# A change to a kernel

A Trainium2 kernel in raw Bass. Each change is traced through the code before it is run; then its result is given, and at the end why.

## The inputs

The reference program's inputs, by name, type and shape:

~~~text
x: float32 [8, 256, 256]
cond_2048: float32 [8, 512]
mask_BxSx1_fk1: float32 [8, 256, 1]
L0_cond_ln_g: float32 [256]
L0_cond_ln_b: float32 [256]
L0_cond_ada_w: float32 [768, 512]
L0_cond_ada_b: float32 [768]
L0_cond_in_proj_w: float32 [1024, 256]
L0_cond_conv_w: float32 [512, 4]
L0_cond_conv_b: float32 [512]
L0_cond_x_proj_w: float32 [96, 512]
L0_cond_dt_proj_w: float32 [512, 64]
L0_cond_dt_proj_b: float32 [512]
L0_cond_A_log: float32 [512, 16]
L0_cond_D_param: float32 [512]
L0_cond_out_proj_w: float32 [256, 512]
L1_cond_ln_w: float32 [256]
L1_cond_ln_b: float32 [256]
L1_cond_Wq: float32 [256, 256]
L1_cond_bq: float32 [256]
L1_cond_Wk: float32 [256, 256]
L1_cond_bk: float32 [256]
L1_cond_Wv: float32 [256, 256]
L1_cond_bv: float32 [256]
L1_cond_W_emb: float32 [512, 512]
L1_cond_b_emb: float32 [512]
L1_cond_ln2_w: float32 [256]
L1_cond_ln2_b: float32 [256]
L1_cond_W_out: float32 [256, 256]
L1_cond_b_out: float32 [256]
~~~

## The kernel

This version passes the check below. Parts that the changes do not touch are left out, as marked.

~~~python
from contextlib import ExitStack
import concourse.bass as bass
from concourse import mybir
F32 = mybir.dt.float32
BF16 = mybir.dt.bfloat16
ALU = mybir.AluOpType
ACT = mybir.ActivationFunctionType
AX = mybir.AxisListType
P = 128
NB, T, D, DI, N = 8, 256, 256, 512, 16
RANK, TAPS, HEADS = 64, 4, 8
DH = D // HEADS
KC = 512 // P
KD = D // P
DC = DI // P
TC = T // P
NQ = 4
UPC = N // NQ
U = DC * UPC
NU = NQ * T
EPS = 1e-5
BIG = 1e37
# ... lines 23 to 28 left out
LAST_B = NB - 1
NROW = (4 * D + NB * T) // P
COLS = {}
# ... lines 32 to 40 left out
def due(g, slot):
    b, at = divmod(g - slot, U)
    return b if at == 0 and 0 <= b < NB else None
# ... lines 44 to 53 left out
def due_by(g, slot, by):
    if g == U + slot + by:
        return 1
    b = due(g, slot)
    return None if b == 1 else b
# ... lines 59 to 63 left out
def build(nc, a, out):
    ctx = ExitStack()
    with ctx:
# ... lines 67 to 72 left out
        def sem(name):
            return ctx.enter_context(nc.semaphore(name))
# ... lines 75 to 100 left out
        u = sb("u", [P, 2, DC, T])
        zs = sb("zs", [P, 2, TC, DI])
        xdbl = sb("xdbl", [ONES_ROW + 1, T])
        conv = sb("conv", [P, DC, T])
        vln = conv
        dt, dtu = sb("dt", [P, 2, DC, T]), sb("dtu", [P, 2, DC, T])
        Br, Cr = sb("Br", [P, N, T]), sb("Cr", [P, N, T])
        hs = sb("hs", [P, DBUF, NQ, T])
        yg = sb("yg", [P, DC, T])
# ... lines 110 to 114 left out
        xh = sb("xh", [P, TC, D])
# ... lines 116 to 120 left out
        vm = sb("vm", [P, TC, D])
# ... lines 122 to 133 left out
        PX = ps("PX", [P, 2, T])
        PY = ps("PY", [P, 2, T])
        PZ = ps("PZ", [P, 2, T])
        staged = hs[:, 5:10].rearrange("p s n t -> p (s n t)")
        adaT = staged[:, 0:3 * KC * D].rearrange("p (k s e) -> p k s e", k=KC, s=3)
# ... lines 139 to 145 stand in the diff
        s_ld_w = sem("ld_w")
        s_ld_post = sem("ld_post")
        s_pool_const = sem("pool_const")
# ... lines 149 to 151 left out
        s_mod_mm = sem("mod_mm")
# ... lines 153 to 165 left out
        s_xhat_ready = sem("xhat_ready")
        s_xT_mm = sem("xT_mm")
        s_xn_ready = sem("xn_ready")
# ... lines 169 to 174 stand in the diff
        s_xdbl_ready = sem("xdbl_ready")
        s_bc_stored = sem("bc_stored")
        s_dt_mm = sem("dt_mm")
# ... lines 178 to 183 stand in the diff
        s_dt_ready = sem("dt_ready")
        s_da_ready = sem("da_ready")
        s_dbu_first = sem("dbu_first")
# ... lines 187 to 207 left out
        s_v_mm = sem("v_mm")
# ... lines 209 to 213 left out
        s_v_ready = sem("v_ready")
# ... lines 215 to 230 left out
        s_yh_ready = sem("yh_ready")
        s_yT_mm = sem("yT_mm")
# ... lines 233 to 236 left out
        b_loaded, c_loaded = [sem(f"b_loaded{q}") for q in range(UPC)], [sem(f"c_loaded{q}") for q in range(UPC)]
# ... lines 238 to 240 left out
        s_last_yg = sem("last_yg")
# ... lines 242 to 249 left out
        def pcol(name, lo=0, hi=None):
            s, e = COLS[name]
            return par[:, s + lo:(e if hi is None else s + hi)]
# ... lines 253 to 258 left out
        def z_bank(b):
            return ring[:, 0, 2:4, :] if b == LAST_B else PZ
        def v_bank(b):
            return ring[:, 1, 0:2, :] if b == LAST_B else PY
# ... lines 263 to 276 left out
        def _(sp):
# ... lines 278 to 282 left out
            def broadcast_b(b, q):
                if b >= 1:
                    sp.wait_ge(s_dbu_ready, U * b - UPC + q)
                sp.dma_start(Br[:, NQ * q:NQ * q + NQ],
                             bc_dram[b % 2, NQ * q:NQ * q + NQ].unsqueeze(0).to_broadcast([P, NQ, T])).then_inc(b_loaded[q], 16)
            def broadcast_c(b, q):
                if b >= 1:
                    last = U * b - UPC + q
# ... lines 291 to 297 left out
            def broadcast_bc(b):
# ... lines 299 to 301 left out
                if b == 0:
                    broadcast_b(b, 0)
                    for q in range(1, UPC):
                        broadcast_b(b, q)
                        broadcast_c(b, q - 1)
                    broadcast_c(b, UPC - 1)
                else:
                    for q in range(UPC):
                        broadcast_b(b, q)
                    for q in range(UPC):
# ... lines 312 to 319 left out
                sp.dma_start(out[b].rearrange("(c p) d -> p c d", p=P), fin[:, :, :]).then_inc(s_out_stored, 16)
            def load_seg(tile, src, seg, n, sem):
                sp.dma_start(tile, src[:, seg:seg + n].rearrange("(k p) e -> p k e", p=P)).then_inc(sem, 16)
# ... lines 323 to 330 stand in the diff
            sp.dma_start(wxp[:, :, :], a["xp_wT"].rearrange("(k p) e -> p k e", p=P)).then_inc(s_ld_w, 16)
            sp.dma_start(wdt[0:RANK, :], a["dt_wT"]).then_inc(s_ld_w, 16)
            sp.dma_start(wdt[ONES_ROW:ONES_ROW + 1, :], a["dt_b"].unsqueeze(0)).then_inc(s_ld_w, 16)
            load_x(1)
            sp.dma_start(gb8[:, :], a["ada_b"][2 * D:3 * D].unsqueeze(0).to_broadcast([NB, D])).then_inc(s_ld_emb, 16)
            load_seg(adaT[:, :, 2], a["ada_wT"], 2 * D, D, s_ld_emb)
            load_seg(embT[:, :, 0], a["W_emb"], 0, D, s_ld_emb)
            load_seg(embT[:, :, 1], a["W_emb"], D, D, s_ld_emb)
# ... lines 339 to 345 left out
            for at, n, lo in ((0, 4 * D, 0), (4 * D, NB * T, 4 * D // P)):
                sp.dma_start(rows_dram[:, at:at + n].rearrange("s (p k) -> p s k", p=P),
                             parts[:, :, lo:lo + n // P]).then_inc(s_split_stored, 16)
# ... lines 349 to 372 left out
        def _(pool):
# ... lines 374 to 386 left out
            def rstd(ready, b, mv, ve, rs, nb, ve_sem, rs_sem, nbp_sem):
                pool.wait_ge(ready, 2 * TC * (b + 1))
                nc.gpsimd.tensor_scalar(ve[:, :], mv[:, :, 1], EPS, None, ALU.add).then_inc(ve_sem, 1)
# ... lines 390 to 392 left out
                nc.gpsimd.tensor_tensor(nb[:, :], mv[:, :, 0], rs[:, :], ALU.mult).then_inc(nbp_sem, 1)
                pool.wait_ge(nbp_sem, b + 1)
                nc.gpsimd.tensor_scalar(nb[:, :], nb[:, :], -1.0, None, ALU.mult).then_inc(rs_sem, 1)
            def rstd0(b):
                if b >= 1:
# ... lines 398 to 403 stand in the diff
                    s_dt_sum, 1)
                pool.wait_ge(s_dt_sum, 2 * b + h + 1)
                nc.gpsimd.tensor_tensor(dtu[:, b % 2, half], dt[:, b % 2, half], u[:, b % 2, half],
                                        ALU.mult).then_inc(s_dtu_ready, 1)
                pool.wait_ge(s_dtu_ready, 2 * b + h + 1)
                nc.gpsimd.memset(dt[:, b % 2, half, 0:1], BIG).then_inc(s_dt_ready, 1)
# ... lines 410 to 414 left out
            def inputs_of(b, i):
                g, dc, q = U * b + i, i // UPC, i % UPC
# ... lines 417 to 424 stand in the diff
                    pool.wait_ge(b_loaded[q], 16 * (b + 1))
                if g >= DBUF:
                    pool.wait_ge(s_y_acc, sums_until(g - DBUF))
                nc.gpsimd.tensor_tensor(
                    hs[:, g % DBUF], dtu[:, b % 2, dc, :].unsqueeze(1).to_broadcast([P, NQ, T]),
                    Br[:, NQ * q:NQ * q + NQ, :], ALU.mult).then_inc(s_dbu_ready, 1)
            def states_times_c(b, i):
                g, q = U * b + i, i % UPC
                pool.wait_ge(s_scan_done, g + 1)
                if i < 2 * UPC:
                    pool.wait_ge(c_loaded[q], 16 * (b + 1))
                nc.gpsimd.tensor_tensor(hs[:, g % DBUF], hs[:, g % DBUF], Cr[:, NQ * q:NQ * q + NQ, :],
                                        ALU.mult).then_inc(s_hc_pool, 1)
            def residual(b):
                pool.wait_ge(s_gated, b + 1)
                nc.gpsimd.tensor_tensor(x1[:, b % 2], x1[:, b % 2], xg[:, b % XBUF], ALU.add).then_inc(s_x1_ready, 1)
# ... lines 441 to 444 left out
            def rstd2(b):
                if b >= 1:
                    pool.wait_ge(s_yh_ready, TC * b)
                rstd(s_st2_ready, b, mv2, ve2, rs2, nb2, s_ve2_ready, s_rs2_ready, s_nbp2)
            for g in range(FIRST, LAST):
                if 0 <= g < NB * U:
                    inputs_of(g // U, g % U)
                if 0 <= g - BEHIND < NB * U and by_pool(g - BEHIND):
                    states_times_c((g - BEHIND) // U, (g - BEHIND) % U)
                for slot, step in ((-17, rstd0), (-1, softplus_0), (3, softplus_1), (26, residual), (28, rstd1),
                                   (40, rstd2)):
                    b = due(g, slot)
                    if b is not None and not (b == LAST_B and slot > 20) and not (b == LAST_B - 1 and step is rstd2):
                        step(b)
            def last_rstd(c, mv, ve, rs, nb, st_sem, rs_sem):
# ... lines 460 to 462 left out
                nc.gpsimd.tensor_tensor(nb[:, c:c + 1], mv[:, c, 0:1], rs[:, c:c + 1], ALU.mult).then_inc(rs_sem, 1)
# ... lines 464 to 467 left out
            pool.wait_ge(s_yh_ready, TC * LAST_B)
# ... lines 469 to 471 left out
        def _(act):
            def setup():
                act.wait_ge(s_ld_par, 32)
                nc.scalar.activation(cT[:, :, :], cT[:, :, :], ACT.Silu).then_inc(s_sc_ready, 1)
                nc.scalar.activation(Aneg[:, :], pcol("A_log"), ACT.Exp).then_inc(s_aexp_ready, 1)
            def normalize(dst, src, rs, nb, ready, cs=range(TC)):
                for c in cs:
                    nc.scalar.activation(dst[:, c, :], src[:, c, :], ACT.Identity, bias=nb[:, c:c + 1],
                                         scale=rs[:, c:c + 1]).then_inc(ready, 1)
# ... lines 481 to 485 left out
            def modulated(b):
# ... lines 487 to 489 left out
                for k in range(KD):
                    nc.scalar.activation(xnT[:, k, :], PX[:, k, :], ACT.Identity, bias=m0b[:, k, b:b + 1],
                                         scale=m0s[:, k, b:b + 1]).then_inc(s_xn_ready, 1)
            def conv_last_tap(b, h):
                act.wait_ge(s_xz_mm, 4 * b + h + 1)
                if b >= 1:
                    act.wait_ge(s_dt_sum, 2 * b - 1 + h)
                for e in range(2):
                    dc = 2 * h + e
                    nc.scalar.activation(conv[:, dc, :], xz_bank(b, h)[:, e, :], ACT.Identity, bias=pcol("conv_b", dc, dc + 1),
                                         scale=pcol("conv_w", TAPS * dc + 3, TAPS * dc + 4)).then_inc(s_conv0_ready, 1)
            def copy_z(b):
# ... lines 502 to 504 left out
                if b >= 2:
                    act.wait_ge(s_ygT_ready, DC * (b - 1))
                nc.scalar.activation(zs[:, b % 2, 0, :], flat(xz_bank(b, 2)), ACT.Copy).then_inc(s_z_ready, 1)
            def silu_z_first(b):
                if b == 0:
                    act.wait_ge(s_xz_mm, 3)
                    nc.scalar.activation(zs[:, 0, 0, :], flat(PZ), ACT.Silu).then_inc(s_z_ready, 2)
                else:
                    act.wait_ge(s_z_ready, 3 * b + 1)
                    nc.scalar.activation(zs[:, b % 2, 0, :], zs[:, b % 2, 0, :], ACT.Silu).then_inc(s_z_ready, 1)
# ... lines 515 to 520 stand in the diff
                    act.wait_ge(s_uD_ready, DC * (b - 1))
                nc.scalar.activation(u[:, b % 2], conv[:, :, :], ACT.Silu).then_inc(s_u_ready, 1)
            def copy_xdbl(b):
                act.wait_ge(s_xp_mm, b + 1)
                if b >= 1:
                    act.wait_ge(s_bc_stored, 16 * b)
                nc.scalar.activation(xdbl[0:ONES_ROW, :], PX[0:ONES_ROW, 0, :], ACT.Copy).then_inc(s_xdbl_ready, 1)
# ... lines 528 to 533 stand in the diff
                nc.scalar.activation(dt[:, b % 2, half], PX[:, :, :], ACT.Relu).then_inc(s_vpos_ready, 1)
                act.wait_ge(s_u_ready, b + 1)
# ... lines 536 to 541 stand in the diff
                nc.scalar.activation(vln[:, half], vln[:, half], ACT.Exp, scale=-1.0).then_inc(s_vexp_ready, 1)
                act.wait_ge(s_vexp_ready, 2 * b + h + 1)
                nc.scalar.activation(vln[:, half], vln[:, half], ACT.Ln, bias=1.0).then_inc(s_vln_ready, 1)
            def skip_term(b, dc):
                if DC * b + dc >= 2:
                    act.wait_ge(s_uD_added, DC * b + dc - 1)
                nc.scalar.activation(uD[:, dc % 2, :], u[:, b % 2, dc, :], ACT.Copy,
# ... lines 549 to 555 stand in the diff
                if g >= 2:
                    if by_pool(g - 2):
                        act.wait_ge(s_scan_done, g - 1)
                    else:
                        act.wait_ge(s_hc_dve, dve_units(g - 1))
                for j in range(NQ):
                    c = N * dc + NQ * q + j
                    ins = nc.scalar.activation(ring[:, g % 2, j, :], dt[:, b % 2, dc, :], ACT.Exp,
                                               scale=Aneg[:, c:c + 1])
                ins.then_inc(s_da_ready, 1)
            def copy_yg(b):
                for h, bank in ((0, z_bank(b)), (1, y_bank(b))):
# ... lines 568 to 571 left out
            def normalize1(b):
                act.wait_ge(s_rs1_ready, 2 * b + 2)
                if b >= 1:
                    act.wait_ge(s_yT_mm, b)
                normalize(xh, x1[:, b % 2], rs1, nb1, s_xh_ready)
            def normalize2(b):
                act.wait_ge(s_rs2_ready, 2 * b + 2)
                act.wait_ge(s_x1T_mm, b + 1)
                normalize(xh, yq, rs2, nb2, s_yh_ready)
            def norm1(b):
# ... lines 582 to 584 left out
                for k in range(KD):
                    nc.scalar.activation(xT_of(b)[:, k, :], z_bank(b)[:, k, :], ACT.Identity, bias=pcol("ln1_b", k, k + 1),
                                         scale=pcol("ln1_w", k, k + 1)).then_inc(s_xT_ready, 1)
            def exp_q(b):
                act.wait_ge(s_qsub_ready, b + 1)
                nc.scalar.activation(qe[:, :, :], qe[:, :, :], ACT.Exp).then_inc(s_qe_ready, 1)
            def exp_k(b):
                act.wait_ge(s_kmax_ready, b + 1)
                for k in range(KD):
                    nc.scalar.activation(ke[:, k, :], k_bank(b)[:, k, :], ACT.Exp, bias=kmax[:, k:k + 1],
                                         accum_out=ksum[:, k:k + 1]).then_inc(s_ke_ready, 1)
            def mask_v(b):
                act.wait_ge(s_v_mm, b + 1)
                for c in range(TC):
                    nc.scalar.activation(vm[:, c, :], v_bank(b)[:, c, :], ACT.Copy,
                                         scale=pcol("mask", TC * b + c, TC * b + c + 1)).then_inc(s_v_ready, 1)
            def copy_qT(b):
                act.wait_ge(s_qT_mm, b + 1)
                nc.scalar.activation(qT[:, :, :], z_bank(b)[:, :, :], ACT.Copy).then_inc(s_qT_ready, 1)
# ... lines 604 to 606 left out
            def silu_h(b):
                act.wait_ge(s_yT_mm, b + 1)
                act.wait_ge(s_emb_ready, 1 + 3 * KD)
                for k in range(KD):
                    nc.scalar.activation(xT_of(b)[:, k, :], z_bank(b)[:, k, :], ACT.Silu, bias=m1b[:, k, b:b + 1],
                                         scale=m1s[:, k, b:b + 1]).then_inc(s_hT_ready, 1)
# ... lines 613 to 615 left out
            def last_normalize2(c):
                act.wait_ge(s_last_rs2, 2 * c + 2)
                act.wait_ge(s_x1T_mm, NB)
                normalize(xhat, yq, rs2, nb2, s_yh_ready, (c,))
            def last_yg(dcs, bank):
                n = len(dcs)
                act.wait_ge(s_last_yback, dcs[-1] + 1)
                act.wait_ge(s_out_mm, LAST_B)
                nc.scalar.activation(yg[:, dcs[0]:dcs[0] + n, :], bank[:, 0:n, :], ACT.Copy).then_inc(s_last_yg, n)
            def last_copy_kT():
                act.wait_ge(s_kT_mm, NB)
# ... lines 627 to 634 stand in the diff
                normalize2(LAST_B - 1)
# ... lines 636 to 642 stand in the diff
                last_normalize2(0)
                last_normalize2(1)
                silu_h(LAST_B)
            def conv_last_tap_0(b):
                conv_last_tap(b, 0)
            def conv_last_tap_1(b):
                conv_last_tap(b, 1)
            def softplus_parts_0(b):
                softplus_parts(b, 0)
            def softplus_parts_1(b):
                softplus_parts(b, 1)
            def silus(b):
# ... lines 655 to 663 stand in the diff
                    silu_h(b - 3)
                nc.scalar.preload_act_table_set("natural_log_exp_and_others")
            setup()
# ... lines 667 to 672 stand in the diff
                        skip_term(b, dc)
                if g == LAST_B * U + 14:
                    last_yg((2,), PX)
                for slot, step in ((-17, normalize0), (-16, modulated), (-15, conv_last_tap_0), (-14, conv_last_tap_1),
# ... lines 677 to 687 stand in the diff
                if (g + 9) % U == 0 and 0 <= (g + 9) // U < NB + 3:
                    silus((g + 9) // U)
            last_steps()
        @block.vector
        def _(dve):
# ... lines 693 to 704 left out
            def conv_taps(b, h):
                dve.wait_ge(s_conv0_ready, DC * b + 2 * h + 2)
                for s in range(1, TAPS):
                    for e in range(2):
                        dc = 2 * h + e
                        if s > 1:
                            dve.wait_ge(s_tap_done, 3 * DC * b + 6 * h + 2 * (s - 2) + e + 1)
                        w = pcol("conv_w", TAPS * dc + 3 - s, TAPS * dc + 4 - s)
# ... lines 713 to 727 stand in the diff
                dve.wait_ge(s_da_ready, g + 1)
                if g == 0:
                    dve.wait_ge(s_dbu_first, 1)
# ... lines 731 to 734 left out
                V.tensor_tensor_scan(driven if by_pool(g) else decays, decays, driven, 0.0, ALU.mult, ALU.add).then_inc(
# ... lines 736 to 739 left out
                if i < 2 * UPC:
                    dve.wait_ge(c_loaded[q], 16 * (b + 1))
                V.tensor_tensor(hs[:, g % DBUF], ring[:, g % 2], Cr[:, NQ * q:NQ * q + NQ, :], ALU.mult).then_inc(s_hc_dve, 1)
            def gate_y(b, dc):
                dve.wait_ge(s_y_acc, U * b + UPC * (dc + 1))
# ... lines 745 to 747 left out
                V.tensor_tensor(ygT[:, :, P * dc:P * dc + P], YT[:, :, :], zs[:, b % 2, :, P * dc:P * dc + P],
                                ALU.mult).then_inc(s_ygT_ready, 1)
            def gate_x(b):
# ... lines 751 to 754 left out
                V.tensor_tensor(x1[:, b % 2], PY[:, :, :], gate[:, b % 2, :].unsqueeze(1).to_broadcast([P, TC, D]),
                                ALU.mult).then_inc(s_gated, 1)
# ... lines 757 to 759 left out
            def max_qk(b):
# ... lines 761 to 769 left out
                if b < LAST_B:
                    dve.wait_ge(s_k_mm, b + 1)
                    V.tensor_reduce(kmax[:, :], PZ[:, :, :], AX.X, ALU.max, negate=True).then_inc(s_kmax_ready, 1)
                if b == LAST_B:
                    dve.wait_ge(s_yh_ready, TC * b)
# ... lines 775 to 781 left out
            def head_blocks(b):
                dve.wait_ge(s_att_mm, b + 1)
                dve.wait_ge(s_krec_ready, b + 1)
                for k in range(KD):
                    V.scalar_tensor_tensor(att[:, k, :], k_bank(b)[:, 0, P * k:P * k + P], rk[:, k:k + 1], blockmask[:, :],
                                           ALU.mult, ALU.mult).then_inc(s_att_ready, 1)
# ... lines 788 to 791 left out
            def normalize_q(b):
# ... lines 793 to 795 left out
                V.tensor_tensor(yq[:, :, :].rearrange("p c (h e) -> p (c h) e", h=HEADS),
                                PY[:, :, :].rearrange("p c (h e) -> p (c h) e", h=HEADS),
                                rq[:, :, :].rearrange("p c h -> p (c h)").unsqueeze(2).to_broadcast(
                                    [P, TC * HEADS, DH]), ALU.mult).then_inc(s_yq_ready, 1)
# ... lines 800 to 802 left out
            def finish(b):
# ... lines 804 to 806 left out
                V.tensor_tensor(fin[:, :, :], PY[:, :, :], x1[:, b % 2], ALU.add).then_inc(s_fin_ready, 1)
            def setup_rows():
                lo, n = COLS["bias_rows"][0], NROW
                V.tensor_scalar(par[:, lo + 4 * D // P:lo + n], par[:, lo + 4 * D // P:lo + n], -1.0, MASKED, ALU.add,
                                ALU.mult).then_inc(s_split_step, 1)
                dve.wait_ge(s_split_step, 1)
                V.tensor_copy(parts[:, 0, :], par[:, lo:lo + n]).then_inc(s_split_step, 1)
                dve.wait_ge(s_split_step, 2)
                V.tensor_tensor(rest[:, :], par[:, lo:lo + n], parts[:, 0, :], ALU.subtract).then_inc(s_split_step, 1)
# ... lines 816 to 821 left out
            def setup():
                dve.wait_ge(s_aexp_ready, 1)
                V.tensor_scalar(Aneg[:, :], Aneg[:, :], -1.0, -1e-30, ALU.mult, ALU.min).then_inc(s_aneg_ready, 1)
                setup_rows()
                dve.wait_ge(s_mod_mm, 1)
                pm = PX[:, 0, 0:2 * KD * NB].rearrange("p (j b) -> p j b", b=NB)
                V.tensor_tensor(mods[:, 0:2 * KD, :], pm, over_batches(pcol("ada_b")), ALU.add).then_inc(s_mod_ready, 1)
                dve.wait_ge(s_mod_ready, 1)
                for k in range(KD):
                    for dst, w in ((m0s, "ln_g"), (m0b, "ln_b")):
                        V.tensor_scalar(dst[:, k, :], mods[:, KD + k, :], 1.0, pcol(w, k, k + 1), ALU.add,
                                        ALU.mult).then_inc(s_mod_ready, 1)
                dve.wait_ge(s_mod_ready, 1 + 2 * KD)
                for k in range(KD):
                    V.tensor_tensor(m0b[:, k, :], m0b[:, k, :], mods[:, k, :], ALU.add).then_inc(s_m0_ready, 2)
            def setup_gate8():
                dve.wait_ge(s_emb_mm, 2)
                V.tensor_tensor(gate8[:, :], PZ[0:NB, 1, :], gb8[:, :], ALU.add).then_inc(s_gate8_ready, 1)
            def add_emb_bias():
                dve.wait_ge(s_emb_mm, 2)
                pm = PZ[:, 0, 0:2 * KD * NB].rearrange("p (j b) -> p j b", b=NB)
                V.tensor_tensor(mods[:, 2 * KD:4 * KD, :], pm, over_batches(pcol("emb_b")),
                                ALU.add).then_inc(s_emb_ready, 1)
                dve.wait_ge(s_emb_ready, 1)
                for k in range(KD):
                    for dst, w in ((m1s, "ln2_w"), (m1b, "ln2_b")):
                        V.tensor_scalar(dst[:, k, :], mods[:, 2 * KD + k, :], 1.0, pcol(w, k, k + 1), ALU.add,
                                        ALU.mult).then_inc(s_emb_ready, 1)
                dve.wait_ge(s_emb_ready, 1 + 2 * KD)
                for k in range(KD):
                    V.tensor_tensor(m1b[:, k, :], m1b[:, k, :], mods[:, 3 * KD + k, :], ALU.add).then_inc(s_emb_ready, 1)
            def last_moments(c, st, mv, ve, src, st_sem):
# ... lines 854 to 857 left out
                V.tensor_scalar(ve[:, c:c + 1], mv[:, c, 1:2], EPS, None, ALU.add).then_inc(st_sem, 1)
                V.tensor_scalar(mv[:, c, 0:1], mv[:, c, 0:1], -1.0, None, ALU.mult).then_inc(st_sem, 1)
            def last_x1(c):
# ... lines 861 to 866 left out
                V.tensor_tensor(x1[:, i, c], last_half(c), gate[:, i, :], ALU.mult).then_inc(s_gated, 1)
                dve.wait_ge(s_gated, LAST_B + c + 1)
                V.tensor_tensor(x1[:, i, c], x1[:, i, c], xg[:, b % XBUF, c], ALU.add).then_inc(s_last_added, 1)
                dve.wait_ge(s_last_added, c + 1)
                last_moments(c, st1, mv1, ve1, x1[:, i], s_last_st1)
            def last_y(c):
                b = LAST_B
                dve.wait_ge(s_y_mm, b + c + 1)
                if c == 0:
                    dve.wait_ge(s_qrec_ready, b + 1)
                    dve.wait_ge(s_qT_mm, b + 1)
                    dve.wait_ge(s_yh_ready, TC * LAST_B)
                V.tensor_tensor(yq[:, c, :].rearrange("p (h e) -> p h e", h=HEADS),
                                last_half(c).rearrange("p (h e) -> p h e", h=HEADS),
                                rq[:, c, :].unsqueeze(2).to_broadcast([P, HEADS, DH]), ALU.mult).then_inc(s_last_added, 1)
                dve.wait_ge(s_last_added, TC + c + 1)
                last_moments(c, st2, mv2, ve2, yq, s_last_st2)
            def last_finish(c):
                i = LAST_B % 2
                dve.wait_ge(s_o_mm, LAST_B + c + 1)
                V.tensor_tensor(x1[:, i, c], last_half(c), x1[:, i, c], ALU.add).then_inc(s_last_out, 1)
            def last_steps():
                gate_y(LAST_B, DC - 1)
                last_x1(0)
                last_x1(1)
                head_blocks(LAST_B - 1)
                normalize_q(LAST_B - 1)
# ... lines 894 to 899 stand in the diff
                finish(LAST_B - 1)
                last_finish(0)
                last_finish(1)
            def conv_taps_0(b):
                conv_taps(b, 0)
            def conv_taps_1(b):
                conv_taps(b, 1)
            for g in range(FIRST, NB * U):
                if g == 0:
# ... lines 909 to 914 stand in the diff
                        gate_y(b, dc)
# ... lines 916 to 922 stand in the diff
                    setup()
                for at, step in ((3, setup_gate8), (8, add_emb_bias)):
                    if g == at:
                        step()
            last_steps()
        @block.tensor
        def _(pe):
            M = nc.tensor.matmul
            def keep_on(n, first=False):
                for i in range(n):
                    M(spare, ones3[:, 0:P], ones3[:, :], start=first and i == 0, stop=False, skip_group_check=True)
            def transposes(dst, src):
                for k in range(2):
# ... lines 936 to 954 stand in the diff
                pe.wait_ge(s_z_ready, 3)
                pe.wait_ge(s_tap_done, 3 * DC)
                for k in range(KC):
                    ins = M(PZ[0:NB, 1, :], cT[:, k, :], adaT[:, k, 2], start=(k == 0), stop=(k == KC - 1))
                ins.then_inc(s_emb_mm, 1)
                pm = PZ[:, 0, 0:2 * KD * NB].rearrange("p (j b) -> p j b", b=NB)
                setup_mods(pm, embT, 0).then_inc(s_emb_mm, 1)
            def transpose_x(b):
# ... lines 963 to 966 left out
                if b >= 1:
                    pe.wait_ge(s_vabs_ready, 2 * b)
                transposes(PX, xhat).then_inc(s_xT_mm, 1)
                if b == 0:
                    keep_on(8)
            def in_proj(b, h):
# ... lines 973 to 979 left out
                elif h == 0:
                    pass
                elif b == 1:
                    if h >= 2:
                        pe.wait_ge(s_tap_done, 3 * DC * b + 6 * (h - 1))
                elif h <= 2:
                    pe.wait_ge(s_tap_done, 3 * DC * b + 6 * h)
                else:
                    pe.wait_ge(s_z_ready, 3 * b + 1)
                if h < 2:
                    for e in range(2):
                        lo = P * (2 * h + e)
                        for k in range(KD):
                            ins = M(xz_bank(b, h)[:, e, :], win[:, k, lo:lo + P], xnT[:, k, :], start=(k == 0),
# ... lines 994 to 1000 left out
                if b == 0 and h == 3:
                    keep_on(12)
# ... lines 1003 to 1013 stand in the diff
            def dt_proj(b, h):
                if h == 0:
                    pe.wait_ge(s_xdbl_ready, b + 1)
                else:
                    pe.wait_ge(s_vabs_ready, 2 * b + 1)
                for e in range(2):
                    lo = P * (2 * h + e)
                    ins = M(PX[:, e, :], wdt[:, lo:lo + P], xdbl[:, :], start=True, stop=True)
                ins.then_inc(s_dt_mm, 1)
                if b == 0:
                    keep_on(8)
            def sum_states(b, i):
                g, dc, q = U * b + i, i // UPC, i % UPC
# ... lines 1027 to 1030 left out
                if q == 0:
                    pe.wait_ge(s_uD_ready, DC * b + dc + 1)
                    if DC * b + dc >= 1:
                        pe.wait_ge(s_ygT_ready, DC * b + dc)
# ... lines 1035 to 1038 left out
                for j in range(NQ):
                    for c in range(TC):
                        ins = M(YT[:, c, :], hs[:, g % DBUF, j, P * c:P * c + P], ident[:, :], is_transpose=True,
                                start=False, stop=(q == UPC - 1 and j == NQ - 1 and c == TC - 1),
                                skip_group_check=True)
                ins.then_inc(s_y_acc, 1)
            def transpose_back(b):
                pe.wait_ge(s_ygT_ready, DC * (b + 1))
# ... lines 1047 to 1049 left out
                elif b < LAST_B:
# ... lines 1051 to 1053 left out
                for h, bank in ((0, z_bank(b)), (1, y_bank(b))):
# ... lines 1055 to 1058 left out
            def out_proj(b):
                if b == 0:
                    pe.wait_ge(s_ld_post, 16 * 6)
                    pe.wait_ge(s_rows_ready, 48)
                pe.wait_ge(s_yg_ready, 2 * (b + 1))
                for c in range(TC):
                    ins = out_half(PY[:, c, :], c)
                ins.then_inc(s_out_mm, 1)
            def last_back(dcs, bank, until):
                pe.wait_ge(s_ygT_ready, DC * LAST_B + until)
# ... lines 1069 to 1081 left out
            def out_half(dst, c):
                for k in range(DC):
                    ins = M(dst, yg[:, k, P * c:P * c + P], wo[:, k, :], start=(k == 0), stop=(k == DC - 1))
                return ins
            def transpose_x1(b):
# ... lines 1087 to 1090 left out
                transposes(PZ, xh).then_inc(s_x1T_mm, 1)
# ... lines 1092 to 1104 left out
            def q_and_k(b):
# ... lines 1106 to 1110 left out
                for h in range(KD):
                    M(PZ[:, h, :], rows3[:, D + P * h:D + P * h + P], ones3[:, :], start=True, stop=False)
                    for k in range(KD):
                        M(PZ[:, h, :], wqkvo[:, 1, k, P * h:P * h + P], xT[:, k, :], start=False, stop=False)
                    ins = M(PZ[:, h, :], ones3[:, 0:P], rows3[:, 4 * D + T * b:4 * D + T * b + T], start=False, stop=True)
                ins.then_inc(s_k_mm, 1)
            def v_rows(b):
                pe.wait_ge(s_qsub_ready, b + 1)
                rows(PY, 2, b).then_inc(s_v_mm, 1)
            def transpose_qk(b):
# ... lines 1121 to 1126 stand in the diff
                for c in range(TC):
                    for h in range(KD):
                        lo = HEADS * c + HEADS // KD * h
                        ins = M(v_bank(b)[:, 0, lo:lo + HEADS // KD] if b == LAST_B else PZ[:, 1, lo:lo + HEADS // KD], qT[:, h, P * c:P * c + P], blockmask[:, 0::DH], start=True,
                                stop=True)
                return ins
            def k_times_v(b):
# ... lines 1134 to 1137 left out
                for h in range(KD):
                    for c in range(TC):
                        ins = M(k_bank(b)[:, 0, P * h:P * h + P], kT[:, c, P * h:P * h + P], vm[:, c, P * h:P * h + P],
                                start=(c == 0), stop=(c == TC - 1))
                ins.then_inc(s_att_mm, 1)
            def q_times_att(b):
                pe.wait_ge(s_att_ready, KD * (b + 1))
                for c in range(TC):
                    for h in range(KD):
                        ins = M(PY[:, c, P * h:P * h + P], qT[:, h, P * c:P * c + P], att[:, h, :], start=True,
                                stop=True)
                ins.then_inc(s_y_mm, 1)
            def transpose_y(b):
                pe.wait_ge(s_yh_ready, TC * (b + 1))
                if b + 1 < LAST_B:
                    pe.wait_ge(s_yg_ready, 2 * b + 3)
                transposes(PZ, xh).then_inc(s_yT_mm, 1)
# ... lines 1155 to 1161 left out
                    ins = nc.tensor.transpose(dst[:, k, P * c:P * c + P], src[:, c, P * k:P * k + P], ident[:, :])
                return ins
            def last_steps():
# ... lines 1165 to 1170 stand in the diff
                k_times_v(b - 1)
                for h in range(KD):
                    M(k[:, h, :], rows3[:, D + P * h:D + P * h + P], ones3[:, :], start=True, stop=False, skip_group_check=True)
# ... lines 1174 to 1184 stand in the diff
                bias_rows(y, 0)
                keep_on(4)
                for j in range(KD):
# ... lines 1188 to 1196 left out
                transposes(PX, ke).then_inc(s_kT_mm, 1)
                for c in range(TC):
                    ins = half_rows(v[:, c, :], 2, b, c)
                ins.then_inc(s_v_mm, 1)
                pe.wait_ge(s_qe_ready, NB)
                transposes(z, qe).then_inc(s_qT_mm, 1)
                pe.wait_ge(s_v_ready, TC * NB)
# ... lines 1204 to 1216 stand in the diff
                turn_half(z, xhat, 0)
                pe.wait_ge(s_yh_ready, TC * b + 2)
                turn_half(z, xhat, 1).then_inc(s_yT_mm, 1)
                for c in range(TC):
                    M(last_half(c), ones3[:, 0:P], rows3[:, 3 * D:4 * D], start=True, stop=False, skip_group_check=True)
                keep_on(6)
# ... lines 1223 to 1229 left out
            def in_proj_0(b):
                in_proj(b, 0)
            def in_proj_1(b):
                in_proj(b, 1)
            def in_proj_2(b):
                in_proj(b, 2)
            def in_proj_3(b):
                in_proj(b, 3)
            def dt_proj_0(b):
                dt_proj(b, 0)
            def dt_proj_1(b):
# ... lines 1241 to 1246 stand in the diff
                        sum_states(summed_after(g) // U, summed_after(g) % U)
# ... lines 1248 to 1259 stand in the diff
                    pe.wait_ge(s_vabs_ready, 2 * NB)
                    last_back((0, 1), PX, 2)
                if g == LAST_B * U + 14:
# ... lines 1263 to 1266 left out
def kernel(x, cond_2048, mask_BxSx1_fk1, L0_cond_ln_g, L0_cond_ln_b, L0_cond_ada_w, L0_cond_ada_b, L0_cond_in_proj_w,
# ... lines 1268 to 1286 left out
    arrays = {
        "x": x, "cT": np.asarray(cond_2048).T, "par": par, "ident": np.eye(P, dtype=np.float32),
        "blockmask": (heads[:, None] == heads[None, :]).astype(np.float32), "ada_wT": np.asarray(L0_cond_ada_w).T,
# ... lines 1290 to 1301 left out
~~~

## The check

Each version is built for the chip and then run in the instruction-level simulator with its race detector on. The run must end, and the outputs must be finite and agree with the reference within bounds. A version can fail by a data race, a semaphore race, a deadlock, NaN or inf, wrong values, a read of memory that it has not written, or a refusal by the build. The simulator fills memory that was never written with NaN and refuses most reads of bytes that still belong to an earlier tile.

## Change 1, to the kernel above

~~~diff
--- before.py
+++ after.py
@@ -139,7 +139,7 @@
         embT = staged[:, 3 * KC * D:5 * KC * D].rearrange("p (k s e) -> p k s e", k=KC, s=2)
         s_ld_par = sem("ld_par")
         s_ld_ident = sem("ld_ident")
-        s_ld_ada = sem("ld_ada")
+        s_ld_ada = [sem(f"ld_ada{i}") for i in range(2)]
         s_ld_emb = sem("ld_emb")
         s_ld_win2 = sem("ld_win2")
         s_ld_win = sem("ld_win")
@@ -169,6 +169,7 @@
         s_xz_mm = sem("xz_mm")
         s_conv0_ready = sem("conv0_ready")
         s_tap_done = sem("tap_done")
+        s_u_first = sem("u_first")
         s_u_ready = sem("u_ready")
         s_z_ready = sem("z_ready")
         s_xp_mm = sem("xp_mm")
@@ -178,6 +179,12 @@
         s_vpos_ready = sem("vpos_ready")
         s_vabs_ready = sem("vabs_ready")
         s_vexp_ready = sem("vexp_ready")
+        s_first_abs = sem("first_abs")
+        s_first_exp = sem("first_exp")
+        s_first_vln = sem("first_vln")
+        s_first_sum = sem("first_sum")
+        s_first_dtu = sem("first_dtu")
+        s_first_dt = sem("first_dt")
         s_vln_ready = sem("vln_ready")
         s_dt_sum = sem("dt_sum")
         s_dtu_ready = sem("dtu_ready")
@@ -323,8 +330,8 @@
             sp.dma_start(cT[:, :, :], a["cT"].rearrange("(k p) b -> p k b", p=P)).then_inc(s_ld_par, 16)
             sp.dma_start(par[:, :], a["par"]).then_inc(s_ld_par, 16)
             load_x(0)
-            load_seg(adaT[:, :, 0], a["ada_wT"], 0, D, s_ld_ada)
-            load_seg(adaT[:, :, 1], a["ada_wT"], D, D, s_ld_ada)
+            load_seg(adaT[:, :, 0], a["ada_wT"], 0, D, s_ld_ada[0])
+            load_seg(adaT[:, :, 1], a["ada_wT"], D, D, s_ld_ada[1])
             sp.dma_start(ident[:, :], a["ident"]).then_inc(s_ld_ident, 16)
             load_seg(win[:, :, 0:DI], a["in_wT"], 0, DI, s_ld_win)
             load_seg(win[:, :, DI:2 * DI], a["in_wT"], DI, DI, s_ld_win2)
@@ -398,6 +405,9 @@
                     pool.wait_ge(s_xhat_ready, TC * b)
                 rstd(s_st0_ready, b, mv0, ve0, rs0, nb0, s_ve0_ready, s_rs0_ready, s_nbp0)
             def softplus_sum(b, h):
+                if (b, h) == (0, 1):
+                    pool.wait_ge(s_dtu_ready, 1)
+                    pool.wait_ge(s_dt_ready, 1)
                 pool.wait_ge(s_vln_ready, 2 * b + h + 1)
                 half = slice(2 * h, 2 * h + 2)
                 nc.gpsimd.tensor_tensor(dt[:, b % 2, half], dt[:, b % 2, half], vln[:, half], ALU.add).then_inc(
@@ -417,8 +427,8 @@
                 if g == 0:
                     return
                 if g == 1:
-                    pool.wait_ge(s_dtu_ready, 1)
-                    pool.wait_ge(s_dt_ready, 1)
+                    pool.wait_ge(s_first_dtu, 1)
+                    pool.wait_ge(s_first_dt, 1)
                 if g == 5:
                     pool.wait_ge(s_emb_mm, 2)
                 if dc == 0:
@@ -515,6 +525,10 @@
             def silu_z_second(b):
                 act.wait_ge(s_xz_mm, 4 * b + 4)
                 nc.scalar.activation(zs[:, b % 2, 1, :], flat(xz_bank(b, 3)), ACT.Silu).then_inc(s_z_ready, 1)
+            def silu_u_half(h):
+                act.wait_ge(s_tap_done, 6 * (h + 1))
+                half = slice(2 * h, 2 * h + 2)
+                nc.scalar.activation(u[:, 0, half], conv[:, half], ACT.Silu).then_inc((s_u_first, s_u_ready)[h], 1)
             def silu_u(b):
                 act.wait_ge(s_tap_done, 3 * DC * (b + 1))
                 if b >= 2:
@@ -528,6 +542,9 @@
             def softplus_parts(b, h):
                 half = slice(2 * h, 2 * h + 2)
                 act.wait_ge(s_dt_mm, 2 * b + h + 1)
+                if (b, h) == (0, 0):
+                    softplus_first()
+                    return
                 if b >= 2:
                     act.wait_ge(s_da_ready, U * (b - 1))
                     act.wait_ge(s_dtu_ready, 2 * (b - 1))
@@ -536,6 +553,21 @@
                 nc.scalar.activation(vln[:, half], PX[:, :, :], ACT.Abs).then_inc(s_vabs_ready, 1)
                 if (b, h) != (0, 1):
                     softplus_log(b, h)
+            def softplus_first():
+                act.wait_ge(s_u_ready, 1)
+                nc.scalar.activation(dt[:, 0, 0], PX[:, 0, :], ACT.Relu)
+                nc.scalar.activation(vln[:, 0], PX[:, 0, :], ACT.Abs).then_inc(s_first_abs, 1)
+                act.wait_ge(s_first_abs, 1)
+                nc.scalar.activation(vln[:, 0], vln[:, 0], ACT.Exp, scale=-1.0).then_inc(s_first_exp, 1)
+                act.wait_ge(s_first_exp, 1)
+                nc.scalar.activation(vln[:, 0], vln[:, 0], ACT.Ln, bias=1.0).then_inc(s_first_vln, 1)
+                nc.scalar.activation(dt[:, 0, 1], PX[:, 1, :], ACT.Relu).then_inc(s_vpos_ready, 1)
+                nc.scalar.activation(vln[:, 1], PX[:, 1, :], ACT.Abs).then_inc(s_vabs_ready, 1)
+            def softplus_second():
+                act.wait_ge(s_vabs_ready, 1)
+                nc.scalar.activation(vln[:, 1], vln[:, 1], ACT.Exp, scale=-1.0).then_inc(s_vexp_ready, 1)
+                act.wait_ge(s_vexp_ready, 1)
+                nc.scalar.activation(vln[:, 1], vln[:, 1], ACT.Ln, bias=1.0).then_inc(s_vln_ready, 1)
             def softplus_log(b, h):
                 half = slice(2 * h, 2 * h + 2)
                 act.wait_ge(s_vabs_ready, 2 * b + h + 1)
@@ -549,7 +581,11 @@
                                      scale=pcol("D_par", dc, dc + 1)).then_inc(s_uD_ready, 1)
             def decays(b, i):
                 g, dc, q = U * b + i, i // UPC, i % UPC
-                if i % (U // 2) == 0:
+                if g == 0:
+                    act.wait_ge(s_first_dt, 1)
+                elif g == UPC:
+                    act.wait_ge(s_dt_ready, 1)
+                elif i % (U // 2) == 0:
                     act.wait_ge(s_dt_ready, 2 * b + i // (U // 2) + 1)
                 if g == 0:
                     act.wait_ge(s_aneg_ready, 1)
@@ -627,8 +663,8 @@
                 nc.scalar.activation(kT[:, :, :], PX[:, :, :], ACT.Copy).then_inc(s_kT_ready, 1)
             def last_steps():
                 copy_qT(LAST_B - 1)
+                last_yg((3,), z_bank(LAST_B))
                 copy_kT(LAST_B - 1)
-                last_yg((3,), z_bank(LAST_B))
                 last_normalize1(0)
                 last_normalize1(1)
                 norm1(LAST_B)
@@ -636,7 +672,6 @@
                 exp_k(LAST_B)
                 last_copy_kT()
                 exp_q(LAST_B)
-                mask_v(LAST_B)
                 copy_qT(LAST_B)
                 nc.scalar.preload_act_table_set("silu_and_others")
                 silu_h(LAST_B - 1)
@@ -655,9 +690,11 @@
                 if b < NB:
                     silu_z_first(b)
                 if b == 0:
-                    silu_u(b)
+                    silu_u_half(0)
                 if b < NB:
                     silu_z_second(b)
+                if b == 0:
+                    silu_u_half(1)
                 if 1 <= b < NB:
                     silu_u(b)
                 if b >= 3:
@@ -667,6 +704,10 @@
             for g in range(FIRST, NB * U):
                 if 0 <= g < NB * U:
                     decays(g // U, g % U)
+                if g == 0:
+                    softplus_parts(0, 1)
+                if g == 1:
+                    softplus_second()
                 for dc in range(DC):
                     b = due(g, UPC * dc - 2)
                     if b is not None:
@@ -677,11 +718,13 @@
                                    (-11, copy_z), (-6, copy_xdbl), (-5, softplus_parts_0), (-3, softplus_parts_1),
                                    (19, copy_yg), (25, normalize1), (26, norm1), (30, exp_q), (30, exp_k), (31, mask_v), (32, copy_qT),
                                    (33, copy_kT), (38, normalize2)):
-                    late = 1 if step in (conv_last_tap_0, conv_last_tap_1) else 0
+                    late = 2 if step in (conv_last_tap_0, conv_last_tap_1) else 1 if step is modulated else 0
                     b = due_soon(g, slot) if step is normalize0 else due_by(g, slot, late)
+                    if (b, step) == (0, softplus_parts_1):
+                        continue
                     if b is not None:
                         step(b)
-                if g == 1:
+                if g == 2:
                     softplus_log(0, 1)
                 if g == LAST_B * U + 13:
                     last_yg((0, 1), PX)
@@ -713,15 +756,22 @@
                         V.scalar_tensor_tensor(conv[:, dc, s:], xz_bank(b, h)[:, e, 0:T - s], w, conv[:, dc, s:], ALU.mult,
                                                ALU.add).then_inc(s_tap_done, 1)
             def first_inputs():
-                dve.wait_ge(s_vln_ready, 1)
-                V.tensor_tensor(dt[:, 0, 0:2], dt[:, 0, 0:2], vln[:, 0:2], ALU.add).then_inc(s_dt_sum, 1)
-                dve.wait_ge(s_dt_sum, 1)
-                V.tensor_tensor(dtu[:, 0, 0:2], dt[:, 0, 0:2], u[:, 0, 0:2], ALU.mult).then_inc(s_dtu_ready, 1)
-                dve.wait_ge(s_dtu_ready, 1)
-                V.memset(dt[:, 0, 0:2, 0:1], BIG).then_inc(s_dt_ready, 1)
+                dve.wait_ge(s_first_vln, 1)
+                V.tensor_tensor(dt[:, 0, 0], dt[:, 0, 0], vln[:, 0], ALU.add).then_inc(s_first_sum, 1)
+                dve.wait_ge(s_first_sum, 1)
+                V.tensor_tensor(dtu[:, 0, 0], dt[:, 0, 0], u[:, 0, 0], ALU.mult).then_inc(s_first_dtu, 1)
+                dve.wait_ge(s_first_dtu, 1)
+                V.memset(dt[:, 0, 0, 0:1], BIG).then_inc(s_first_dt, 1)
                 dve.wait_ge(b_loaded[0], 16)
                 V.tensor_tensor(hs[:, 0], dtu[:, 0, 0, :].unsqueeze(1).to_broadcast([P, NQ, T]), Br[:, 0:NQ, :],
                                 ALU.mult).then_inc(s_dbu_first, 1)
+            def second_inputs():
+                dve.wait_ge(s_vln_ready, 1)
+                V.tensor_tensor(dt[:, 0, 1], dt[:, 0, 1], vln[:, 1], ALU.add).then_inc(s_dt_sum, 1)
+                dve.wait_ge(s_dt_sum, 1)
+                V.tensor_tensor(dtu[:, 0, 1], dt[:, 0, 1], u[:, 0, 1], ALU.mult).then_inc(s_dtu_ready, 1)
+                dve.wait_ge(s_dtu_ready, 1)
+                V.memset(dt[:, 0, 1, 0:1], BIG).then_inc(s_dt_ready, 1)
             def scan_unit(b, i):
                 g = U * b + i
                 q = i % UPC
@@ -894,6 +944,10 @@
                 stats2(LAST_B - 1)
                 max_qk(LAST_B)
                 sum_k(LAST_B)
+                dve.wait_ge(s_v_mm, NB)
+                for c in range(TC):
+                    V.tensor_scalar(vm[:, c, :], v_bank(LAST_B)[:, c, :], pcol("mask", TC * LAST_B + c, TC * LAST_B + c + 1), None,
+                                    ALU.mult).then_inc(s_v_ready, 1)
                 head_blocks(LAST_B)
                 last_y(0)
                 last_y(1)
@@ -909,6 +963,8 @@
                     first_inputs()
                 if 0 <= g < NB * U:
                     scan_unit(g // U, g % U)
+                if g == 1:
+                    second_inputs()
                 for dc in range(DC):
                     b = due(g, UPC * (dc + 1))
                     if b is not None:
@@ -916,7 +972,7 @@
                 for slot, step in ((-25, stats0), (-16, conv_taps_0), (-14, conv_taps_1), (21, gate_x),
                                    (22, stats1), (27, max_qk), (30, sum_k), (32, head_blocks), (33, normalize_q),
                                    (34, stats2), (40, finish)):
-                    b = due_by(g, slot, 2 if step in (conv_taps_0, conv_taps_1) else 0)
+                    b = due_by(g, slot, 3 if step in (conv_taps_0, conv_taps_1) else 0)
                     if b is not None:
                         step(b)
                 if g == -21:
@@ -936,19 +992,20 @@
                     for c in range(2):
                         ins = nc.tensor.transpose(dst[:, k, P * c:P * c + P], src[:, c, P * k:P * k + P], ident[:, :])
                 return ins
-            def setup_mods(pm, w, lo):
+            def setup_mods(pm, w, lo, loads=None):
                 for j in range(2 * KD):
+                    if loads and j % KD == 0:
+                        pe.wait_ge(loads[j // KD], 16)
                     for k in range(KC):
                         ins = M(pm[:, j, :], w[:, k, lo + j // KD, P * (j % KD):P * (j % KD) + P], cT[:, k, :],
                                 start=(k == 0), stop=(k == KC - 1))
                 return ins
             def setup_ada():
                 pe.wait_ge(s_pool_const, 4)
-                keep_on(40, True)
+                keep_on(32, True)
                 pe.wait_ge(s_sc_ready, 1)
-                pe.wait_ge(s_ld_ada, 32)
                 pm = PX[:, 0, 0:2 * KD * NB].rearrange("p (j b) -> p j b", b=NB)
-                setup_mods(pm, adaT, 0).then_inc(s_mod_mm, 1)
+                setup_mods(pm, adaT, 0, s_ld_ada).then_inc(s_mod_mm, 1)
                 keep_on(4)
             def setup_emb():
                 pe.wait_ge(s_ld_emb, 64)
@@ -1003,11 +1060,15 @@
             def x_proj(b):
                 if b >= 1:
                     pe.wait_ge(s_z_ready, 3 * b + 3)
-                pe.wait_ge(s_u_ready, b + 1)
                 if b == 0:
                     pe.wait_ge(s_ld_w, 48)
                     pe.wait_ge(s_pool_const, 8)
+                    pe.wait_ge(s_u_first, 1)
+                else:
+                    pe.wait_ge(s_u_ready, b + 1)
                 for k in range(DC):
+                    if (b, k) == (0, DC // 2):
+                        pe.wait_ge(s_u_ready, 1)
                     ins = M(PX[0:RANK + 2 * N, 0, :], wxp[:, k, :], u[:, b % 2, k, :], start=(k == 0),
                             stop=(k == DC - 1))
                 ins.then_inc(s_xp_mm, 1)
@@ -1121,6 +1182,9 @@
                 pe.wait_ge(s_qe_ready, b + 1)
                 pe.wait_ge(s_ke_ready, KD * (b + 1))
                 transposes(PZ, qe).then_inc(s_qT_mm, 1)
+                if b < LAST_B - 1:
+                    transpose_k(b)
+            def transpose_k(b):
                 pe.wait_ge(s_v_ready, TC * (b + 1))
                 transposes(PY, ke).then_inc(s_kT_mm, 1)
             def head_sums(b):
@@ -1165,6 +1229,7 @@
                 b = LAST_B
                 y, z, v, k = y_bank(b), z_bank(b), v_bank(b), k_bank(b)
                 last_back((3,), z, DC)
+                transpose_k(b - 1)
                 pe.wait_ge(s_last_yg, DC)
                 for c in range(TC):
                     out_part(c, (3,)).then_inc(s_out_mm, 1)
@@ -1174,11 +1239,11 @@
                     M(k[:, h, :], ones3[:, 0:P], rows3[:, 4 * D + T * b:4 * D + T * b + T], start=False, stop=False,
                       skip_group_check=True)
                 bias_rows(v, 2)
-                q_times_att(b - 1)
-                keep_on(10)
+                keep_on(3)
                 pe.wait_ge(s_xh_ready, TC * b + 1)
                 turn_half(z, xhat, 0)
-                keep_on(3)
+                q_times_att(b - 1)
+                keep_on(2)
                 pe.wait_ge(s_xh_ready, TC * b + 2)
                 turn_half(z, xhat, 1).then_inc(s_x1T_mm, 1)
                 pe.wait_ge(s_gated, NB)
@@ -1204,13 +1269,13 @@
                 k_times_v(b)
                 pe.wait_ge(s_qT_ready, NB)
                 head_sums(b).then_inc(s_last_heads, 1)
-                pe.wait_ge(s_yh_ready, TC * b)
-                transposes(PZ, xh).then_inc(s_yT_mm, 1)
                 pe.wait_ge(s_att_ready, KD * NB)
                 for c in range(TC):
                     for h in range(KD):
                         ins = M(last_half(c)[:, P * h:P * h + P], qT[:, h, P * c:P * c + P], att[:, h, :], start=True, stop=True)
                     ins.then_inc(s_y_mm, 1)
+                pe.wait_ge(s_yh_ready, TC * b)
+                transposes(PZ, xh).then_inc(s_yT_mm, 1)
                 output(b - 1)
                 keep_on(4)
                 pe.wait_ge(s_yh_ready, TC * b + 1)
@@ -1241,6 +1306,9 @@
                 dt_proj(b, 1)
             setup_ada()
             for g in range(FIRST, NB * U):
+                b = due(g, 19)
+                if b is not None:
+                    out_proj(b)
                 if 0 <= g < NB * U and not by_pool(g):
                     sum_states(g // U, g % U)
                     if summed_after(g) is not None:
@@ -1248,12 +1316,12 @@
                 if g == LAST_B * U + 12:
                     pe.wait_ge(s_last_yg, 2)
                     last_back((2,), PX, 3)
-                for slot, step in ((17, transpose_back), (19, out_proj), (-19, transpose_x), (-18, in_proj_0), (-16, in_proj_1), (-14, in_proj_2),
+                for slot, step in ((17, transpose_back), (-19, transpose_x), (-18, in_proj_0), (-16, in_proj_1), (-14, in_proj_2),
                                    (-13, in_proj_3), (39, output), (-9, x_proj), (-8, dt_proj_0), (-6, dt_proj_1),
                                    (23, transpose_x1), (24, q_and_k),
                                    (28, v_rows), (29, transpose_qk), (31, k_times_v), (31, q_times_att),
                                    (35, transpose_y)):
-                    b = due_by(g, slot, -2 if step is in_proj_1 else 1 if step is in_proj_2 else 2 if step is in_proj_3 else 0)
+                    b = due_by(g, slot, -2 if step is in_proj_1 else 2 if step in (in_proj_2, in_proj_3) else 0)
                     if b is not None and not (b == LAST_B - 1 and step in (k_times_v, q_times_att)):
                         step(b)
                 if g == LAST_B * U + 10:
~~~

### Trace

1. The hunks in order.
- `s_ld_ada` becomes two semaphores, and `s_u_first` and six `s_first_*` semaphores are added.
- SP: `adaT` segments 0 and 1 each signal their own semaphore.
- Pool: `softplus_sum(0,1)` gains two waits, and `inputs_of` at g=1 waits on `s_first_dtu` and `s_first_dt`.
- ACT: `silu_u_half`, `softplus_first` and `softplus_second` (`u`, `dt`, `vln`, PX), new `decays` waits, a reordered `last_steps`, `mask_v(LAST_B)` removed, late offsets 2 and 1.
- DVE: `first_inputs` covers dc=0, `second_inputs` covers dc=1, batch 7's `vm` is computed here, conv taps of batch 1 are one unit later.
- PE: load waits inside `setup_mods`, fewer `keep_on`, a split wait in `x_proj`, `transpose_k` split out, tail reordering, `out_proj` at the head of the iteration, `in_proj_2` at +2.

2. Constants: DC=4, UPC=4, U=16, KD=2, TC=2. In `setup_mods`, j=0 waits `loads[0]` and j=2 waits `loads[1]`. The operand is `w[:, k, lo + j // KD, ...]`, so j=0,1 read segment 0 and j=2,3 read segment 1. Each semaphore gets exactly one 16-count DMA. `setup_emb` passes no loads and keeps its own wait of 64. Eight semaphores are added; the declared total is partly left out, so no sum can be formed.

3. u in halves. `conv_taps(0,0)` makes 3·2=6 increments of `s_tap_done`, `conv_taps(0,1)` the next 6. `silu_u_half(0)` waits 6 and half 1 waits 12. `s_u_ready` rises only with half 1, so it is 1 after batch 0, as `silu_u(1)` requires to bring it to 2. `x_proj(0)` waits `s_u_first` for k=0,1 and `s_u_ready` before k=2. Every u chunk is written before its matmul.

4. Does `softplus_first` destroy conv (`vln = conv`) too early? It waits `s_u_ready` 1, raised by the ACT instruction behind half 0. The Trainium skill's TensorE page calls ACT strict FIFO, so both reads of conv are done. Abs, Exp and Ln in place are separated by `s_first_abs` and `s_first_exp`. For chunk 1, the Abs raises `s_vabs_ready` to 1 after all PX reads, and `dt_proj(0,1)` waits 2·0+1=1 before overwriting PX. Closed.

5. Counts of shared semaphores. `s_vabs_ready`: 1 from `softplus_first`, 2 from `softplus_parts(0,1)` at ACT g=0. `s_vexp_ready` and `s_vln_ready`: 1 from `softplus_second` (g=1), 2 from `softplus_log(0,1)` (g=2). All are ACT increments in program order, matching 2b+h+1.
`s_dt_sum`, `s_dtu_ready` and `s_dt_ready` get 1 from DVE and 2 from Pool. Could Pool increment first? `pool.wait_ge(s_dtu_ready, 1)` and `pool.wait_ge(s_dt_ready, 1)` now stand before Pool's add, and DVE raises `s_dt_sum` before those. No wait can be met by the wrong increment.

6. Readers of dt and dtu. `decays(0)` waits `s_first_dt`; `decays(4)` waits `s_dt_ready` 1; `decays(8)` computes 0+1+1=2. Pool units 1 to 3 use dtu chunk 0 under `s_first_dtu`. Unit 4 uses chunk 1: Pool's slot 3 ran `softplus_1(0)` at g=3; its body is left out, but the `(0, 1)` waits in `softplus_sum` are reached there, so `s_dtu_ready` is at least 1 before g=4. The body of `softplus_0` is also left out; DVE owned batch 0's first half before the change as well.

7. Can `conv_last_tap(1,0)` overwrite vln still being read? It waits `s_dt_sum` 2·1−1+0=1. That increment is DVE's chunk 1 add, after DVE itself waited `s_first_sum` 1, so both chunks have been read. `conv_last_tap(1,1)` waits 2, Pool's add of the other half.

8. Deadlock at the start. PE at g=−3 runs `transpose_x(1)`, waiting `s_vabs_ready` 2, now raised at ACT g=0 after `decays(0)`. That needs `s_first_dt` from DVE, which needs `s_first_vln` from ACT g=−5, which needs `dt_proj(0,0)` at PE g=−8. `softplus_parts(0,1)` needs `dt_proj(0,1)`, PE g=−6. All precede PE g=−3.
`modulated(1)` moves to ACT g=16−16+1=1, after vabs 2. `in_proj(1,0)` follows; ACT and DVE units 0 and 1 need no PE sum.

9. Batch 1's projection. ACT taps at g=3 and 4, DVE taps at g=3 and 5, `in_proj_2` at PE g=4, `in_proj_3` at g=5. `in_proj_2` waits tap count 12+6=18, from DVE g=3. `in_proj_3` waits 24, from DVE g=5.
Does DVE g=5 need later PE work? `scan_unit(5)` needs Pool's unit 5, which waits `s_emb_mm` 2. DVE's `setup_gate8` at g=3 also waits that; before the change `in_proj_3`, already at PE g=5, needed DVE's g=4 taps, which stand after it. So `setup_emb` had to precede it in PE order.
`gate_y(0,0)` at DVE g=4 likewise already stood before those taps. ACT `copy_z(1)` at g=5 needs batch 1's h=2 projection, PE g=4, after `decays(5)` is issued. `x_proj(1)` at PE g=7 waits z count 6, ACT g=7. No cycle.

10. `out_proj`: `due(g,19)` and the former `due_by(g,19,0)` give the same units. At g=19 it waits `s_yg_ready` 2 from ACT g=19, whose decays need unit 17 from DVE and no PE sum of unit 19. It only moves ahead of `sum_states`, which writes YT, while this writes PY. At b=6 it runs at g=115, before the g=122 to 126 tail branches.

11. Tail, `transpose_k(6)`. `transpose_qk(6)` (g=125) now skips it; PE `last_steps` issues it after `last_back((3,), z, DC)`. It waits `s_v_ready` 14 from ACT `mask_v(6)` at g=127, so PY has been read. ACT order is `last_yg((3,))` then `copy_kT(6)`, the same as PE's. `last_yg` needs `s_out_mm` 7, met by `out_proj(6)`. No cross-wait.

12. `q_times_att(6)` moves behind the first `turn_half`. It needs DVE `head_blocks(6)`, after `last_x1(0)` and `last_x1(1)`. Those feed the xhat halves and, of PE's `last_steps`, wait only for `out_part`, earlier on PE. Its PY write is ordered behind `copy_kT(6)` through kT, `k_times_v(6)` and `s_att_ready`.

13. Batch 7's mask on DVE: one PSUM input, a `[P,1]` SBUF scalar, an SBUF output, legal by the VectorE page. It waits `s_v_mm` 8, raised by PE after both halves. Old vm was read by `k_times_v(6)`, earlier on PE. `s_v_ready` passes from ACT (14) to DVE (16); PE waited for 14 before `s_v_mm` 8, so increments are ordered.
Does DVE reach it while PE waits 16? It follows `sum_k(7)`, whose body is left out. The printed PE order places `head_sums` after the 16 wait; a wait on `s_last_heads` inside `sum_k` would close a cycle, but no printed line shows one. `last_y` only takes `s_qrec_ready` after `head_blocks(7)`.

14. `transposes(PZ, xh)` now follows batch 7's `s_y_mm`. `last_y(0)` waits `s_yh_ready` 14, from ACT `normalize2(6)`, which does not need it. `silu_h(6)` waits the later transpose, and ACT's `last_normalize2` comes after; PE waits for its halves only after `output(6)`. No cycle. `xh` is not rewritten, since the last batch uses `xhat`.

15. Weighing: no fault is found in printed lines. The riskiest new access is the chunk-wise vln/conv reuse in batch 0, closed by `conv_last_tap`'s `s_dt_sum` wait behind DVE's `s_first_sum` wait. The remaining doubt is the unseen body of `sum_k` and hidden users of `s_ld_ada`. The forecast is a pass.

Verdict before the run: it passes the check (chance of passing: 86 in 100).

### Result

The version passed the check. It also gave the right result on a Trainium2 chip.

## Why change 1 passed

A near version failed with a semaphore race:

~~~text
SemaphoreRace: DVE (I-2429) waits for semaphore $150 dt_sum >= 1, which can be met by DVE (I-2427) (incremented it to 1) and also by Pool (I-318) (incremented it to 2): on hardware the wait may pass after either.
~~~

From that version to this one:

~~~diff
--- before.py
+++ after.py
@@ -406,4 +406,7 @@
                 rstd(s_st0_ready, b, mv0, ve0, rs0, nb0, s_ve0_ready, s_rs0_ready, s_nbp0)
             def softplus_sum(b, h):
+                if (b, h) == (0, 1):
+                    pool.wait_ge(s_dtu_ready, 1)
+                    pool.wait_ge(s_dt_ready, 1)
                 pool.wait_ge(s_vln_ready, 2 * b + h + 1)
                 half = slice(2 * h, 2 * h + 2)
@@ -427,7 +430,4 @@
                     pool.wait_ge(s_first_dtu, 1)
                     pool.wait_ge(s_first_dt, 1)
-                if g == UPC:
-                    pool.wait_ge(s_dtu_ready, 1)
-                    pool.wait_ge(s_dt_ready, 1)
                 if g == 5:
                     pool.wait_ge(s_emb_mm, 2)
~~~

The tightest place is `s_dt_sum`, which DVE raises to 1 in `second_inputs` and Pool raises to 2 in `softplus_sum(0, 1)`. DVE then waits `dve.wait_ge(s_dt_sum, 1)` before its multiply by `u[:, 0, 1]`.

If nothing orders Pool's add behind DVE's own add, either increment can satisfy it. The wait would then not prove that `dt[:, 0, 1]` has been summed.

In the passing version, Pool stands at `pool.wait_ge(s_dtu_ready, 1)` and `pool.wait_ge(s_dt_ready, 1)` before its add. DVE raises those two only after its own wait on `s_dt_sum`, so Pool's increment comes behind the wait.

The near version had the same two waits in `inputs_of` under `if g == UPC:`. Pool calls `softplus_1` at slot 3, so it reached the add before unit 4's waits. The message names this: `dt_sum >= 1` can be met by DVE (to 1) and by Pool (to 2).

Moving the waits also keeps unit 4 covered, since it follows slot 3 in Pool's program. The rule, that a wait must not be open to either of two increments with no order between them, comes from the message; the order comes from the code.

The trace in hindsight. The forecast was right. Step 5 decided it: it asked whether Pool could increment first and closed that with the two moved waits. Step 6 rightly carried their cover on to unit 4. Steps 6 and 13 rested partly on left-out lines: the body of `softplus_0`, and `sum_k`, where a wait on `s_last_heads` was left open. The pass settles for the checker that no such cycle exists, and that no unseen user of `s_ld_ada` breaks the build; the correct chip run agrees.

To carry over. When a block of work is split so that two engines raise one semaphore in turn, check that the second engine's increment is ordered behind the first one's, here by standing behind the first engine's own later increments, and not merely that the final counts match.
